# A change to a kernel

A Trainium2 kernel in raw Bass. Each change is traced through the code before it is run; then its result is given, and at the end why.

## The inputs

From the reference program:

~~~python
kernel_name = 'mk_seq_postln_d2_jaxref_r8_988a43'
~~~

The reference program's inputs, by name, type and shape:

~~~text
L0_attn_x: float32 [2, 1024, 256]
L0_attn_w_qkv: float32 [768, 256]
L0_attn_w_out: float32 [256, 256]
L0_attn_b_out: float32 [256]
L0_ffn_w_gate: int8 [256, 1024]
L0_ffn_w_up: int8 [256, 1024]
L0_ffn_w_down: int8 [1024, 256]
L0_ffn_s_gate: float32 [1024]
L0_ffn_s_up: float32 [1024]
L0_ffn_s_down: float32 [256]
L1_attn_wqkv: float32 [768, 256]
L1_attn_wg: float32 [256, 256]
L1_attn_wo: float32 [256, 256]
L1_attn_gn_weight: float32 [4]
L1_attn_gn_bias: float32 [4]
L1_ffn_gate_w: float32 [64, 256]
L1_ffn_experts_w1: float32 [64, 176, 256]
L1_ffn_experts_w2: float32 [64, 256, 176]
L1_ffn_shared_gate_up: float32 [704, 256]
L1_ffn_shared_down: float32 [256, 352]
~~~

## The kernel

This version passes the check below. Parts that the changes do not touch are left out, as marked.

~~~python
from contextlib import ExitStack
import concourse.bass as bass
from concourse import mybir
F32 = mybir.dt.float32
BF16 = mybir.dt.bfloat16
F16 = mybir.dt.float16
I8 = mybir.dt.int8
I32 = mybir.dt.int32
U32 = mybir.dt.uint32
ALU = mybir.AluOpType
ACT = mybir.ActivationFunctionType
AX = mybir.AxisListType
P = 128
BATCH, SEQ, E = 2, 1024, 256
TOK = BATCH * SEQ
KT = E // P
NT = TOK // P
CH = 512
NCH = TOK // CH
EPS = 1e-5
CREDIT = 1
H0, D0 = 16, 16
G0 = 4
GROUPS = BATCH * H0 // G0
KTS = SEQ // P
QC = SEQ // CH
PARTS = 3
PAIRS = ((0, 0), (0, 1), (1, 0), (1, 1), (0, 2), (2, 0))
STACK = len(PAIRS) * D0
ROWS = STACK + PARTS
SCALE0 = float(D0) ** -0.5
def scope(nc, ctx, tag):
    made = []
    def sb(name, shape, dt=F32):
        return ctx.enter_context(nc.sbuf_tensor(f"{tag}_{name}", shape, dt))
    def ps(name, shape=(P, CH), dt=F32):
        return ctx.enter_context(nc.psum_tensor(f"{tag}_{name}", list(shape), dt))
    def sem(name):
        made.append(nc.alloc_semaphore(f"{tag}_{name}"))
        return made[-1]
    def clear():
        if made:
            nc.clear_and_free_semaphores(made)
            nc.all_engine_barrier()
    ctx.callback(clear)
    return sb, ps, sem
def attend(nc, a, keep):
    with ExitStack() as ctx:
        sb, ps, sem = scope(nc, ctx, "attn")
        x, x_t, ident, ident_bf, o_tok = (keep[n] for n in ("x", "x_t", "ident", "ident_bf", "o_tok"))
        QT = CH // P
        QB = CH // 32
        NB = G0 * QT
        UNITS = GROUPS * QC
        STEPS = UNITS * KTS
        SCORES = UNITS * NB
        BUFS, BANKS, SLOTS = 3, 3, 6
        AHEAD = NB + 8
        LOADS = 2 * len(PAIRS)
        w_qk = sb("w_qk", [P, KT, 2 * E])
        w_v = sb("w_v", [P, KT, E])
        bias = sb("bias", [P, E])
        parts = sb("parts", [P, SLOTS, PARTS, CH], BF16)
        rest = sb("rest", [P, 2, CH])
        q_st = [sb(f"q_st{i}", [P, G0, SEQ], BF16) for i in range(BUFS)]
        k_st = [sb(f"k_st{i}", [P, G0, SEQ], BF16) for i in range(BUFS)]
        v_st = sb("v_st", [P, BATCH, KTS, H0, 2 * D0])
        probs = [sb(f"probs{i}", [P, G0, CH]) for i in range(2)]
        neg = [sb(f"neg{i}", [P, NB, KTS]) for i in range(2)]
        neg_rest = sb("neg_rest", [P, NB, KTS])
        neg_parts = sb("neg_parts", [P, NB, 32], BF16)
        neg_rows = [sb(f"neg_rows{i}", [P, CH], BF16) for i in range(2)]
        least = sb("least", [P, NB])
        gap = sb("gap", [P, NB, KTS])
# ... lines 75 to 81 stand in the diff
        st_ps = [ps(f"st{i}") for i in range(BANKS)]
        o_ps = ps("o")
        mx_ps = [ps(f"mx{i}", (P, 2 * CH)) for i in range(2)]
        loaded = [sem(f"loaded{c}") for c in range(NCH)]
        weights, v_weights, x_in, ready, biased = (sem(n) for n in (
            "weights", "v_weights", "x_in", "ready", "biased"))
        projected, high_done, rest_done, mid_done, low_done = (sem(n) for n in (
            "projected", "high_done", "rest_done", "mid_done", "low_done"))
        saved = [sem(f"saved{i}") for i in range(SLOTS)]
        v_done, v_kept = sem("v_done"), sem("v_kept")
        stack = [sem(f"stack{i}") for i in range(BUFS)]
        marked = sem("marked")
        scored, maxed = sem("scored"), sem("maxed")
        neg_chain, neg_split, neg_turned, neg_out = (sem(n) for n in (
            "neg_chain", "neg_split", "neg_turned", "neg_out"))
        neg_in = [sem(f"neg_in{i}") for i in range(2)]
        least_in, gap_in, wj_in = sem("least_in"), sem("gap_in"), sem("wj_in")
# ... lines 99 to 106 stand in the diff
        ring, slot = [], {}
        def claim(*what):
            slot[what] = len(ring)
            ring.append(what)
        def dealt(s):
            first = AHEAD + 2 * s
            return range(min(first, SCORES), min(first + 2, SCORES))
        for n in range(NB + 2):
            claim("score", n)
        claim("neg", 0)
        for n in range(NB + 2, AHEAD):
            claim("score", n)
        for s in range(STEPS):
            for n in dealt(s):
                claim("score", n)
            if s % KTS == 5 and s // KTS + 1 < UNITS:
                claim("neg", s // KTS + 1)
        block = ctx.enter_context(nc.Block())
        @block.sync
        def _(sp):
            def save(n):
                c, m = blocks[n]
                qk, half, b, cc = m // 2, m % 2, c // QC, c % QC
                sp.wait_ge(low_done, n + 1)
                for p in range(2):
                    sp.dma_start(a["parts"][2 * (2 * b + half) + p, qk, :, :, cc * CH:(cc + 1) * CH]
                                 .rearrange("a r t -> r a t"),
                                 parts[64 * p:64 * p + 64, n % SLOTS]).then_inc(saved[n % SLOTS], 16)
            def load_stack(g):
                for n in range(4 * (g // 2), 4 * (g // 2) + 4):
                    sp.wait_ge(saved[n % SLOTS], 32 * saves[n])
                if g >= BUFS:
                    sp.wait_ge(st_made, (g - BUFS + 1) * QC * KTS * G0)
                for j, (qp, kp) in enumerate(PAIRS):
                    rows = slice(D0 * j, D0 * j + D0)
                    sp.dma_start(k_st[g % BUFS][rows], a["parts"][g, 1, kp].rearrange("(h d) t -> d h t", d=D0)
                                 ).then_inc(stack[g % BUFS], 16)
                    sp.dma_start(q_st[g % BUFS][rows], a["parts"][g, 0, qp].rearrange("(h d) t -> d h t", d=D0)
                                 ).then_inc(stack[g % BUFS], 16)
            def place_neg(m):
                g, c = m // QC, m % QC
                sp.wait_ge(neg_out, m + 1)
                for h in range(G0):
                    sp.dma_start(q_st[g % BUFS][96:P, h, c * CH:(c + 1) * CH],
                                 neg_rows[m % 2][32 * h:32 * h + 32]).then_inc(neg_in[m % 2], 16)
            def place_wj(m):
                sp.wait_ge(wj_in, m + 1)
                sp.dma_start(a["wj"][m], wj[m % 2][:]).then_inc(wj_saved[m % 2], 16)
                sp.wait_ge(wj_saved[m % 2], 16 * (m // 2 + 1))
                if m >= 2:
                    sp.wait_ge(coef_in, m - 1)
                for h in range(G0):
                    sp.dma_start(wq[m % 2][32 * h:32 * h + 32].rearrange("r (t a) k -> r t a k", a=4),
                                 a["wj"][m].rearrange("(a r) (t h) k -> h r t a k", r=32, h=G0)[h]
                                 ).then_inc(wq_in[m % 2], 16)
            sp.dma_start(w_qk[:], a["w_qk"].rearrange("(k p) n -> p k n", p=P)).then_inc(weights, 16)
            for c in range(NCH):
                sp.dma_start(x_t[:, :, c * CH:(c + 1) * CH],
                             a["x_t"].rearrange("(k p) n -> p k n", p=P)[:, :, c * CH:(c + 1) * CH]
                             ).then_inc(loaded[c], 16)
            for n in range(len(blocks)):
                save(n)
                if n == 3:
                    load_stack(0)
                if n == 5:
                    load_stack(1)
                if n == 11:
                    load_stack(2)
            sp.wait_ge(ready, 10)
            for i in range(1, BUFS):
                sp.dma_start(k_st[i][STACK:P], k_st[0][STACK:P]).then_inc(marked, 16)
            sp.dma_start(x[:], a["x"].rearrange("(t p) n -> p t n", p=P)).then_inc(x_in, 16)
            sp.dma_start(bias[:], a["b_out"].partition_broadcast(P)).then_inc(x_in, 16)
            place_neg(0)
            place_wj(0)
            for m in range(1, UNITS):
                if m % QC == 1 and m >= 2 * QC - 1 and m // QC + BUFS - 1 < GROUPS:
                    load_stack(m // QC + BUFS - 1)
                place_neg(m)
                place_wj(m)
            for i in range(BUFS):
                sp.wait_ge(stack[i], 16 * LOADS * len(range(i, GROUPS, BUFS)))
        @block.gpsimd
        def _(pool):
            done = 0
            def ordered(instruction):
                nonlocal done
                instruction.then_inc(ready, 1)
                done += 1
                pool.wait_ge(ready, done)
            ordered(pool.memset(v_st[:], 1.0))
            for m in (ident_bf, ident):
                ordered(pool.memset(m[:], 0.0))
                ordered(pool.affine_select(out=m[:], in_=m[:], compare_op=ALU.not_equal, fill=1.0,
                                           base=0, pattern=[[-1, P]], channel_multiplier=1))
            ordered(pool.memset(neg_parts[:], 0.0))
            marks = k_st[0][STACK:P].rearrange("r h (j k) -> r h j k", k=P)
            ordered(pool.memset(marks, 0.0))
            for part in range(PARTS):
                ordered(pool.affine_select(out=marks, in_=marks, compare_op=ALU.not_equal, fill=1.0,
                                           base=-KTS * part, pattern=[[0, G0], [-1, KTS], [0, P]],
                                           channel_multiplier=1))
            ordered(pool.memset(keep["neg_half"][:], -0.5))
            def split_neg(m):
                now = neg[m % 2]
                part = [neg_parts[:, :, j * KTS:(j + 1) * KTS] for j in range(PARTS)]
                pool.wait_ge(maxed, m * NB + NB)
                if m:
                    pool.wait_ge(neg_turned, m)
                pool.tensor_copy(part[0], now[:]).then_inc(neg_chain, 1)
                pool.wait_ge(neg_chain, 3 * m + 1)
                pool.tensor_tensor(neg_rest[:], now[:], part[0], ALU.subtract).then_inc(neg_chain, 1)
                pool.wait_ge(neg_chain, 3 * m + 2)
                pool.tensor_copy(part[1], neg_rest[:]).then_inc(neg_chain, 1)
                pool.wait_ge(neg_chain, 3 * m + 3)
                pool.tensor_tensor(part[2], neg_rest[:], part[1], ALU.subtract).then_inc(neg_split, 1)
                pool.wait_ge(least_in, m + 1)
                if m:
                    pool.wait_ge(wj_in, m)
                pool.tensor_tensor(gap[:], least[:].unsqueeze(2).to_broadcast([P, NB, KTS]), now[:],
                                   ALU.subtract).then_inc(gap_in, 1)
# ... lines 228 to 236 stand in the diff
                pool.wait_ge(sum_chain, 3 * u + 1)
                pool.tensor_tensor(prod[:, 0:4], prod[:, 0:4], prod[:, 4:8], ALU.add).then_inc(sum_chain, 1)
# ... lines 239 to 248 stand in the diff
                    combine(u - 1)
# ... lines 250 to 255 stand in the diff
            def project(n):
                c, m = blocks[n]
                pe.wait_ge(loaded[c], 16)
                if n >= BANKS:
                    pe.wait_ge(rest_done, n - BANKS + 1)
                for k in range(KT):
                    mm = pe.matmul(st_ps[n % BANKS][:], w_qk[:, k, m * P:(m + 1) * P],
                                   x_t[:, k, c * CH:(c + 1) * CH], start=(k == 0), stop=(k == KT - 1))
                mm.then_inc(projected, 1)
            def project_v(t):
                n = len(blocks) + t
                if t < BANKS:
                    pe.wait_ge(rest_done, n - BANKS + 1)
                else:
                    pe.wait_ge(v_kept, t - BANKS + 1)
                for k in range(KT):
                    mm = pe.matmul(st_ps[n % BANKS][:, 0:E], x_t[:, k, t * P:(t + 1) * P], w_v[:, k, :],
                                   start=(k == 0), stop=(k == KT - 1))
                mm.then_inc(v_done, 1)
            def free_slot(r):
                if r >= 2:
                    kind, n = ring[r - 2]
                    pe.wait_ge(maxed if kind == "score" else neg_out, n + 1)
                return mx_ps[r % 2]
            def score(n):
                m, i = n // NB, n % NB
                g, c = m // QC, m % QC
                qt, h = i // G0, i % G0
                if i == 0 and c == 0:
                    pe.wait_ge(stack[g % BUFS], 16 * LOADS * (g // BUFS + 1))
                bank = free_slot(slot["score", n])
                q = q_st[g % BUFS][0:STACK, h, c * CH + qt * P:c * CH + (qt + 1) * P]
                for half in range(2):
                    mm = pe.matmul(bank[:, half * CH:(half + 1) * CH], q,
                                   k_st[g % BUFS][0:STACK, h, half * CH:(half + 1) * CH], start=True, stop=True)
                mm.then_inc(scored, 1)
            def turn_neg(m):
                bank = free_slot(slot["neg", m])
                pe.wait_ge(neg_split, m + 1)
                for qt in range(QT):
                    mm = pe.transpose(bank[:].bitcast(BF16)[:, qt * P:(qt + 1) * P],
                                      neg_parts[:, qt * G0:(qt + 1) * G0].rearrange("p h r -> p (h r)"), ident_bf[:])
                mm.then_inc(neg_turned, 1)
            def scores_t(s, h):
                u, kt = s // KTS, s % KTS
                g, c = u // QC, u % QC
                n = s * G0 + h
                if n >= BANKS:
                    pe.wait_ge(exp_done, n - BANKS + 1)
                pe.matmul(st_ps[n % BANKS][:], k_st[g % BUFS][:, h, kt * P:(kt + 1) * P],
                          q_st[g % BUFS][:, h, c * CH:(c + 1) * CH], start=True, stop=True).then_inc(st_made, 1)
            def pv(s):
                u, kt = s // KTS, s % KTS
                g = u // QC
                b, head = g // 4, G0 * (g % 4)
                if s:
                    pe.wait_ge(pv_kept, s)
                pe.wait_ge(exp_done, G0 * (s + 1))
                for h in range(G0):
                    mm = pe.matmul(o_ps[32 * h:32 * h + 32, :], v_st[:, b, kt, head + h], probs[s % 2][:, h],
                                   start=True, stop=True)
                mm.then_inc(pv_done, 1)
            pe.wait_ge(weights, 16)
            for n in range(len(blocks)):
                project(n)
            pe.wait_ge(v_weights, 16)
            for t in range(NT):
                project_v(t)
                score(t)
            pe.wait_ge(ready, 11)
            score(NB)
            score(NB + 1)
            turn_neg(0)
            for n in range(NB + 2, AHEAD):
                score(n)
            pe.wait_ge(v_kept, NT)
            pe.wait_ge(marked, 16 * (BUFS - 1))
            for s in range(STEPS):
                u, kt = s // KTS, s % KTS
                if kt == 0:
                    pe.wait_ge(neg_in[u % 2], 16 * G0 * (u // 2 + 1))
                deal = list(dealt(s))
                scores_t(s, 0)
                scores_t(s, 1)
                for n in deal[0:1]:
                    score(n)
                scores_t(s, 2)
                if s >= 1:
                    pv(s - 1)
                scores_t(s, 3)
                for n in deal[1:2]:
                    score(n)
                if kt == 5 and u + 1 < UNITS:
                    turn_neg(u + 1)
            pv(STEPS - 1)
        @block.scalar
        def _(act):
            act.dma_start(w_v[:], a["w_v"].rearrange("(k p) n -> p k n", p=P)).then_inc(v_weights, 16)
            for n in range(len(blocks)):
                act.wait_ge(projected, n + 1)
                if n >= SLOTS:
                    act.wait_ge(saved[n % SLOTS], 32 * saves[n - SLOTS])
                act.activation(parts[:, n % SLOTS, 0], st_ps[n % BANKS][:], ACT.Copy).then_inc(high_done, 1)
            act.wait_ge(ready, 1)
            for t in range(NT):
                act.wait_ge(v_done, t + 1)
                act.activation(v_st[:, t // KTS, t % KTS, :, 0:D0],
                               st_ps[(len(blocks) + t) % BANKS][:, 0:E].rearrange("p (h d) -> p h d", d=D0),
                               ACT.Copy).then_inc(v_kept, 1)
            def keep_neg(m):
                act.wait_ge(neg_turned, m + 1)
                if m >= 2:
                    act.wait_ge(neg_in[m % 2], 16 * G0 * (m // 2))
                act.activation(neg_rows[m % 2][:], mx_ps[slot["neg", m] % 2][:].bitcast(BF16)[:, 0:CH],
                               ACT.Copy).then_inc(neg_out, 1)
            def weigh(m):
                act.wait_ge(gap_in, m + 1)
                if m >= 2:
                    act.wait_ge(wj_saved[m % 2], 16 * (m // 2))
                act.activation(wj[m % 2][:], gap[:], ACT.Exp, scale=SCALE0).then_inc(wj_in, 1)
            keep_neg(0)
            weigh(0)
            for s in range(STEPS):
                u, kt = s // KTS, s % KTS
                if s >= 2:
                    act.wait_ge(pv_done, s - 1)
                for h in range(G0):
                    n = s * G0 + h
                    act.wait_ge(st_made, n + 1)
                    act.activation(probs[s % 2][:, h], st_ps[n % BANKS][:], ACT.Exp, scale=SCALE0).then_inc(exp_done, 1)
                    if kt == 6 and h == 0 and u + 1 < UNITS:
                        keep_neg(u + 1)
                if kt == 7 and u + 1 < UNITS:
                    weigh(u + 1)
        @block.vector
        def _(dve):
            for n in range(len(blocks)):
                dve.wait_ge(high_done, n + 1)
                dve.tensor_tensor(rest[:, n % 2], st_ps[n % BANKS][:], parts[:, n % SLOTS, 0],
                                  ALU.subtract).then_inc(rest_done, 1)
                dve.wait_ge(rest_done, n + 1)
                dve.tensor_copy(parts[:, n % SLOTS, 1], rest[:, n % 2]).then_inc(mid_done, 1)
                dve.wait_ge(mid_done, n + 1)
                dve.tensor_tensor(parts[:, n % SLOTS, 2], rest[:, n % 2], parts[:, n % SLOTS, 1],
                                  ALU.subtract).then_inc(low_done, 1)
            def reduce(n):
                m, i = n // NB, n % NB
                if i == 0 and m >= 2:
                    dve.wait_ge(gap_in, m - 1)
                dve.wait_ge(scored, n + 1)
                dve.tensor_reduce(neg[m % 2][:, i], mx_ps[slot["score", n] % 2][:].rearrange("p (j k) -> p j k", k=P),
                                  AX.X, ALU.max, negate=True).then_inc(maxed, 1)
            def find_least(m):
                dve.wait_ge(maxed, m * NB + NB)
                if m:
                    dve.wait_ge(gap_in, m)
                dve.tensor_reduce(least[:], neg[m % 2][:], AX.X, ALU.min).then_inc(least_in, 1)
            def turn_pv(s):
                u, kt = s // KTS, s % KTS
                if kt == 0 and u >= 2:
# ... lines 416 to 436 stand in the diff
            for n in range(NB, AHEAD):
                reduce(n)
            for s in range(STEPS):
                deal = list(dealt(s))
                for n in deal[0:1]:
                    reduce(n)
                if s % KTS == 4 and s // KTS + 1 < UNITS:
# ... lines 444 to 455 stand in the diff
TC = CH // P
HALVES = 2
X_SCALE = 1024.0
REST_SCALE = 16.0
def norm_parts(makers, keep, turn=True):
    sb, ps, sem = makers
    norm = dict(x=keep["x"], x_t=keep["x_t"], ident=keep["ident"], half=keep["neg_half"],
                turn_ps=[ps(f"turn{k}") for k in range(KT)] if turn else None,
                stats=sb("ln_stats", [P, NT, 6]), mv=sb("ln_mv", [P, NT, 2]),
                var=sb("ln_var", [P, NT]), rstd=sb("ln_rstd", [P, NT]))
    for name in ("summed", "stat", "aggr", "var_in", "rstd_in", "normed", "turned", "kept"):
        norm[name] = sem(name)
    return norm
def norm_add(dve, norm, t, y):
    x = norm["x"]
    return dve.tensor_tensor(x[:, t], y, x[:, t], ALU.add).then_inc(norm["summed"], 1)
def norm_measure(dve, norm, c):
    stats, mv = norm["stats"], norm["mv"]
    for t in range(c * TC, (c + 1) * TC):
        dve.wait_ge(norm["summed"], t + 1)
        dve.bn_stats(stats[:, t], norm["x"][:, t]).then_inc(norm["stat"], 1)
    for t in range(c * TC, (c + 1) * TC):
        dve.wait_ge(norm["stat"], t + 1)
        dve.bn_aggr(mv[:, t], stats[:, t]).then_inc(norm["aggr"], 1)
    dve.wait_ge(norm["aggr"], (c + 1) * TC)
    dve.tensor_scalar(norm["var"][:, c * TC:(c + 1) * TC], mv[:, c * TC:(c + 1) * TC, 1], EPS, None,
                      ALU.add).then_inc(norm["var_in"], 1)
def norm_root(pool, norm, c):
    pool.wait_ge(norm["var_in"], c + 1)
    pool.tensor_tensor(norm["rstd"][:, c * TC:(c + 1) * TC], norm["var"][:, c * TC:(c + 1) * TC],
                       norm["half"][:, 0:TC], ALU.pow).then_inc(norm["rstd_in"], 1)
def norm_scale(dve, norm, c):
    x, mv, rstd = norm["x"], norm["mv"], norm["rstd"]
    dve.wait_ge(norm["rstd_in"], c + 1)
    for t in range(c * TC, (c + 1) * TC):
        dve.tensor_scalar(x[:, t], x[:, t], mv[:, t, 0:1], rstd[:, t:t + 1],
                          ALU.subtract, ALU.mult).then_inc(norm["normed"], 1)
def norm_turn(pe, norm, c):
    if c:
        pe.wait_ge(norm["kept"], KT * c)
    for t in range(TC):
        pe.wait_ge(norm["normed"], c * TC + t + 1)
        for k in range(KT):
            mm = pe.transpose(norm["turn_ps"][k][:, t * P:(t + 1) * P],
                              norm["x"][:, c * TC + t, k * P:(k + 1) * P], norm["ident"][:])
    mm.then_inc(norm["turned"], 1)
def norm_keep(act, norm, c):
    act.wait_ge(norm["turned"], c + 1)
    for k in range(KT):
        act.activation(norm["x_t"][:, k, c * CH:(c + 1) * CH], norm["turn_ps"][k][:],
                       ACT.Copy).then_inc(norm["kept"], 1)
def project_out(nc, a, keep):
    with ExitStack() as ctx:
        sb, ps, sem = scope(nc, ctx, "out0")
        o_tok = keep["o_tok"]
        w = sb("w", [P, KT, E])
        o_t = [sb(f"o_t{i}", [P, KT, CH]) for i in range(2)]
        y_ps = [ps(f"y{i}") for i in range(2)]
        w_up, w_down, s_up, s_down = (keep[n] for n in ("w_up", "w_down", "s_up", "s_down"))
        raw_up = sb("raw_up", [P, 2, KT, INTER], I8)
        raw_down = sb("raw_down", [P, MT, E], I8)
        weights, o_turned, made = (sem(n) for n in ("weights", "o_turned", "made"))
        raw_in, scales, cast = (sem(n) for n in ("raw_in", "scales", "cast"))
        norm = norm_parts((sb, ps, sem), keep)
        block = ctx.enter_context(nc.Block())
        @block.sync
        def _(sp):
            sp.dma_start(w[:], a["w_out"].rearrange("(k p) n -> p k n", p=P)).then_inc(weights, 16)
            for j, name in enumerate(("w_gate", "w_up")):
                sp.dma_start(raw_up[:, j], a[name].bitcast(I8).rearrange("(k p) n -> p k n", p=P)).then_inc(raw_in, 16)
            sp.dma_start(raw_down[:], a["w_down"].bitcast(I8).rearrange("(k p) n -> p k n", p=P)).then_inc(raw_in, 16)
            for j, name in enumerate(("s_gate", "s_up")):
                sp.dma_start(s_up[:, j], a[name]).then_inc(scales, 16)
            sp.dma_start(s_down[:], a["s_down"].partition_broadcast(P)).then_inc(scales, 16)
            sp.wait_ge(scales, 48)
        @block.vector
        def _(dve):
            def turn(c):
                if c >= 2:
                    dve.wait_ge(made, (c - 1) * TC)
                for k in range(KT):
                    dve.transpose(o_t[c % 2][:, k],
                                  o_tok[:, KT * (c // QC) + k, c % QC * (CH // 32):(c % QC + 1) * (CH // 32)]
# ... lines 539 to 557 left out
        def _(pe):
            pe.wait_ge(weights, 16)
            for c in range(NCH + LAG):
                if c < NCH:
                    for t in range(c * TC, (c + 1) * TC):
                        pe.wait_ge(o_turned, KT * (c + 1))
                        if t >= 2:
                            pe.wait_ge(norm["summed"], t - 1)
# ... lines 566 to 581 left out
def quantised_ffn(nc, a, keep):
    with ExitStack() as ctx:
        sb, ps, sem = scope(nc, ctx, "ffn0")
# ... lines 585 to 648 left out
        def _(dve):
            def split_x(c):
# ... lines 651 to 653 left out
                dve.tensor_scalar(parts[:, 0], chunk, X_SCALE, None, ALU.mult).then_inc(split, 1)
                dve.wait_ge(split, HALVES * c + 1)
                dve.scalar_tensor_tensor(out=x_rest[:], in0=chunk, scalar=X_SCALE, in1=parts[:, 0],
                                         op0=ALU.mult, op1=ALU.subtract).then_inc(halved, 1)
                dve.wait_ge(halved, c + 1)
                dve.tensor_scalar(parts[:, 1], x_rest[:], REST_SCALE, None, ALU.mult).then_inc(split, 1)
            split_x(0)
            def close(c):
                for t in range(c * TC, (c + 1) * TC):
                    dve.wait_ge(made, t + 1)
                    if t >= 2:
                        dve.wait_ge(norm["summed"], t - 1)
                    dve.tensor_tensor(y_sb[t % 2][:], y_ps[t % 2][:, 0:E], s_down[:], ALU.mult).then_inc(scaled, 1)
# ... lines 667 to 670 left out
            for c in range(NCH + 1):
                if c < NCH:
                    for m in range(MT):
# ... lines 674 to 680 left out
                        dve.scalar_tensor_tensor(out=fused[c % 2][:, m], in0=u_ps[n % 2][:],
                                                 scalar=s_up[:, 1, m:m + 1], in1=gate[n % 2][:],
                                                 op0=ALU.mult, op1=ALU.mult).then_inc(fuse, 1)
# ... lines 684 to 705 left out
def retention(nc, a, keep):
    with ExitStack() as ctx:
        sb, ps, sem = scope(nc, ctx, "ret")
# ... lines 709 to 761 left out
        def _(pool):
# ... lines 763 to 774 left out
            for n, (c, side, m) in enumerate(rot):
                pool.wait_ge(cos_done, n + 1)
                pool.wait_ge(sin_done, n + 1)
                pool.tensor_tensor(qk_t[:, side, m, c * CH:(c + 1) * CH], part[:, n % 2], swapped[:, n % 2],
                                   ALU.add).then_inc(rot_done, 1)
            for n, (c, m) in enumerate(gates):
                pool.wait_ge(g_r, n + 1)
                pool.tensor_tensor(g_num[:, n % 2], g_num[:, n % 2], g_exp[:, n % 2], ALU.mult).then_inc(g_q, 1)
# ... lines 783 to 787 left out
        def _(pe):
# ... lines 789 to 831 left out
            for t in range(NT):
                n = t % KTS
                if t:
                    pe.wait_ge(state_in, t)
                for h in range(H1):
                    r, m = D1 * (h % 2), h // 2
                    mm = pe.matmul(banks[4 + m][r:r + D1, 0:D1], k_tok[:, t, h * D1:(h + 1) * D1],
                                   v[:, t, h * D1:(h + 1) * D1], start=(n == 0), stop=(n == KTS - 1),
# ... lines 840 to 863 left out
            for c in range(NCH + LAG):
                if c < NCH:
                    for t in range(c * TC, (c + 1) * TC):
                        b = t // KTS
                        pe.wait_ge(weighed, KT * (b + 1))
                        if t >= 2:
                            pe.wait_ge(norm["summed"], t - 1)
# ... lines 871 to 905 left out
        def _(dve):
            swap = [i ^ 1 for i in range(32)]
            for n, (c, side, m) in enumerate(rot):
# ... lines 909 to 913 left out
                dve.tensor_tensor(part[:, n % 2], banks[n % 2][:], tab[(n // 2) % 2][:, side, 0],
                                  ALU.mult).then_inc(cos_done, 1)
                dve.wait_ge(swap_done, n + 1)
                dve.tensor_tensor(swapped[:, n % 2], swapped[:, n % 2], tab[(n // 2) % 2][:, side, 1],
                                  ALU.mult).then_inc(sin_done, 1)
            def gate_parts(n):
# ... lines 920 to 926 left out
                dve.scalar_tensor_tensor(out=g_num[:, n % 2], in0=g_exp[:, n % 2], scalar=2.0, in1=g_exp[:, n % 2],
                                         op0=ALU.add, op1=ALU.mult).then_inc(g_n, 1)
                dve.wait_ge(g_n, n + 1)
                dve.tensor_scalar(g_exp[:, n % 2], g_num[:, n % 2], 2.0, None, ALU.add).then_inc(g_d, 1)
            def gate_inverse(n):
                dve.wait_ge(g_d, n + 1)
                dve.reciprocal(g_exp[:, n % 2], g_exp[:, n % 2]).then_inc(g_r, 1)
            def gate_close(n):
                c, m = gates[n]
                dve.wait_ge(g_q, n + 1)
                dve.tensor_tensor(mish[:, m, c * CH:(c + 1) * CH], mish[:, m, c * CH:(c + 1) * CH],
                                  g_num[:, n % 2], ALU.mult).then_inc(g_done, 1)
            dve.wait_ge(groot, 7)
            for t in range(NT):
# ... lines 941 to 943 left out
                for i in range(2):
                    dve.tensor_tensor(masked[t % 2][:, i], banks[i][:, 0:KT * P].rearrange("p (m t) -> p m t", m=KT),
                                      causal[:], ALU.mult).then_inc(mask_done, 1)
# ... lines 947 to 960 left out
            for b in range(BATCH):
                for m in range(KT):
                    i = b * KT + m
                    dve.wait_ge(ret_in, KTS * (b + 1))
# ... lines 965 to 973 left out
            dve.tensor_tensor(gtmp[:, 0], mean, mean, ALU.mult).then_inc(gsq, 1)
            dve.wait_ge(gsq, 1)
            dve.tensor_tensor(var, var, gtmp[:, 0], ALU.add).then_inc(gsq, 1)
# ... lines 977 to 980 left out
            dve.tensor_tensor(gtmp[:, 0], gtmp[:, 1], gtmp[:, 1], ALU.mult).then_inc(gsq, 1)
# ... lines 982 to 984 left out
            dve.tensor_scalar(gtmp[:, 2], gtmp[:, 2], 0.0, EPS, ALU.max, ALU.add).then_inc(gsq, 1)
            dve.wait_ge(gpow, 1)
            dve.wait_ge(consts, 32)
            for b in range(BATCH):
                dve.tensor_tensor(gtmp[:, 4, b * KT:(b + 1) * KT], gtmp[:, 3, b * KT:(b + 1) * KT], gn[:, 0],
                                  ALU.mult).then_inc(gsq, 1)
            dve.wait_ge(gsq, 8)
            dve.tensor_tensor(gtmp[:, 0], gtmp[:, 1], gtmp[:, 4], ALU.mult).then_inc(gsq, 1)
# ... lines 993 to 998 left out
            for b in range(BATCH):
                for m in range(KT):
                    i = b * KT + m
                    r = ret[:, m, b * SEQ:(b + 1) * SEQ]
                    dve.tensor_scalar(r, r, gtmp[:, 4, i:i + 1], gtmp[:, 5, i:i + 1], ALU.mult,
                                      ALU.add).then_inc(applied, 1)
                    dve.wait_ge(applied, i + 1)
                    dve.tensor_tensor(r, r, mish[:, m, b * SEQ:(b + 1) * SEQ], ALU.mult).then_inc(weighed, 1)
# ... lines 1007 to 1019 left out
def route(nc, a, keep):
    with ExitStack() as ctx:
        sb, ps, sem = scope(nc, ctx, "route")
# ... lines 1023 to 1037 left out
        before = sb("before", [P, P], BF16)
# ... lines 1039 to 1143 left out
        def _(dve):
# ... lines 1145 to 1160 left out
            chain(dve.tensor_tensor(expo[:], best[:, :, 0:TOP], best[:, :, 0:1].to_broadcast([P, NT, TOP]),
                                    ALU.subtract))
            dve.wait_ge(exp_in, 1)
            chain(dve.tensor_reduce(esum[:], expo[:], AX.X, ALU.add))
            chain(dve.reciprocal(esum[:], esum[:]))
            chain(dve.tensor_tensor(weight[:], expo[:], esum[:].unsqueeze(2).to_broadcast([P, NT, TOP]), ALU.mult))
            for k in range(TOP):
                op = dve.tensor_tensor(chosen[:, k], iota[:, 0:EXPERTS].unsqueeze(1).to_broadcast([P, NT, EXPERTS]),
                                       best_f[:, :, k:k + 1].to_broadcast([P, NT, EXPERTS]), ALU.is_equal)
            chain(op)
            chain(dve.tensor_copy(member[:], chosen[:, 0]))
            for k in range(1, TOP):
                chain(dve.tensor_tensor(member[:], member[:], chosen[:, k], ALU.add))
            for t in range(NT):
                chain(dve.tensor_tensor(sums[:, t + 1], sums[:, t], member[:, t], ALU.add))
            assert steps == A_VC
            dve.wait_ge(counted, 1)
            chain(dve.tensor_scalar(count_i[:, 0:1], m_ps[0:EXPERTS, 0:1], float(P - 1), None, ALU.add))
            chain(dve.tensor_single_scalar(count_i[:, 1:2], count_i[:, 0:1], 7, ALU.logical_shift_right))
            chain(dve.tensor_copy(n_tiles[:], count_i[:, 1:2].to_broadcast([EXPERTS, P])))
            dve.wait_ge(based, 1)
            chain(dve.tensor_scalar(base[:], m_ps[:, 0:EXPERTS], float(P), None, ALU.mult))
# ... lines 1183 to 1185 left out
            chain(dve.tensor_reduce(owner_f[:], past[:], AX.X, ALU.add))
# ... lines 1187 to 1189 left out
            for i in range(2):
                chain(dve.tensor_tensor(place[:, i * PER_BANK:(i + 1) * PER_BANK],
                                        l_ps[i][:].rearrange("p (t e) -> p t e", e=EXPERTS),
                                        base[:].unsqueeze(1).to_broadcast([P, PER_BANK, EXPERTS]), ALU.add))
            for k in range(TOP):
                chain(dve.tensor_tensor(pick[:], place[:], chosen[:, k], ALU.mult))
                chain(dve.tensor_reduce(slot[:, :, k], pick[:], AX.X, ALU.add))
# ... lines 1197 to 1202 left out
            for n, (t, k) in enumerate(pairs):
# ... lines 1204 to 1207 left out
                dve.tensor_scalar(hot_high[:, n % HOTS, 0], iota[:], high[:, t, k:k + 1], float(t),
                                  ALU.is_equal, ALU.mult)
                dve.tensor_scalar(hot_high[:, n % HOTS, 1], iota[:], high[:, t, k:k + 1], lane[:, 0:1],
                                  ALU.is_equal, ALU.mult).then_inc(hot_in, 1)
            dve.wait_ge(hot_used, len(pairs))
            chain(dve.tensor_scalar(tok_f[:], m_ps[:, 0:TILES], float(P), None, ALU.mult))
            chain(dve.tensor_tensor(tok_f[:], m_ps[:, TILES:2 * TILES], tok_f[:], ALU.add))
            chain(dve.tensor_copy(tok_i[:], tok_f[:]))
def experts(nc, a, keep):
    with ExitStack() as ctx:
        sb, ps, sem = scope(nc, ctx, "exp")
# ... lines 1219 to 1257 left out
        def _(pool):
            pool.sem_inc(stepped, CREDIT)
            with pool.Fori(0, TURNS) as i:
                steps = 0
                def held(semaphore, value):
# ... lines 1263 to 1265 left out
                    pool.tensor_tensor(spare[:], ident[:, 0:1], ident[:, 1:2], ALU.add).then_inc(stepped, 1)
# ... lines 1267 to 1277 left out
            pool.tensor_tensor(spare[:], ident[:, 0:1], ident[:, 1:2], ALU.add).then_inc(stepped, 1)
# ... lines 1279 to 1364 left out
def combine(nc, a, keep):
    with ExitStack() as ctx:
        sb, ps, sem = scope(nc, ctx, "comb")
# ... lines 1368 to 1407 left out
        def _(pe):
# ... lines 1409 to 1419 left out
            def shared_down(c):
                for t in range(c * TC, (c + 1) * TC):
                    if t >= 2:
                        pe.wait_ge(norm["summed"], t - 1)
# ... lines 1424 to 1443 left out
        def _(dve):
            def fuse_shared(c):
                for m, rows in enumerate(SH_TILES):
# ... lines 1447 to 1451 left out
                    dve.tensor_tensor(sh_h[c % 2][0:rows, m], u_ps[n % 2][0:rows, :], sh_gate[n % 2][0:rows],
                                      ALU.mult).then_inc(fuse, 1)
            def gather(c):
                for t in range(c * TC, (c + 1) * TC):
                    for k in range(TOP):
# ... lines 1457 to 1460 left out
                        dve.scalar_tensor_tensor(x[:, t], got[n % B][:], weight[:, t, k:k + 1], x[:, t],
                                                 ALU.mult, ALU.add).then_inc(added, 1)
# ... lines 1463 to 1476 left out
        sb, ps, sem = scope(nc, ctx, "moe")
# ... lines 1478 to 1482 left out
def program(nc, a, out, stages=9):
    with ExitStack() as ctx:
        sb, ps, sem = scope(nc, ctx, "keep")
        keep = dict(x=sb("x", [P, NT, E]), x_t=sb("x_t", [P, KT, TOK]), ident=sb("ident", [P, P]),
                    ident_bf=sb("ident_bf", [P, P], BF16), neg_half=sb("neg_half", [P, NT]))
        if stages >= 0:
            with ExitStack() as own:
                sb0 = scope(nc, own, "l0")[0]
                keep.update(o_tok=sb0("o_tok", [P, 2 * BATCH, SEQ // 32, 2 * D0]))
# ... lines 1492 to 1506 left out
        sb, ps, sem = scope(nc, ctx, "store")
# ... lines 1508 to 1515 left out
def lay_out(i):
# ... lines 1517 to 1523 left out
    w = t(np.asarray(i["L0_attn_w_out"])).reshape(KT, 2, G0, D0, E)
# ... lines 1525 to 1558 left out
def scratch(nc, a):
    a["parts"] = nc.dram_tensor("parts", (GROUPS, 2, PARTS, G0 * D0, SEQ), BF16, kind="Internal").ap()
    a["wj"] = nc.dram_tensor("wj", (GROUPS * QC, P, G0 * CH // P, KTS), F32, kind="Internal").ap()
# ... lines 1562 to 1564 left out
~~~

## The check

Each version is built for the chip and then run in the instruction-level simulator with its race detector on. The run must end, and the outputs must be finite and agree with the reference within bounds. A version can fail by a data race, a semaphore race, a deadlock, NaN or inf, wrong values, a read of memory that it has not written, or a refusal by the build. The simulator fills memory that was never written with NaN and refuses most reads of bytes that still belong to an earlier tile.

## Change 1, to the kernel above

~~~diff
--- before.py
+++ after.py
@@ -75,7 +75,7 @@
         wj = [sb(f"wj{i}", [P, NB, KTS]) for i in range(2)]
         wq = [sb(f"wq{i}", [P, QB, KTS]) for i in range(2)]
         coef = [sb(f"coef{i}", [P, QB, KTS]) for i in range(2)]
-        total = sb("total", [P, QB])
+        total = [sb(f"total{i}", [P, QB]) for i in range(2)]
         prod = sb("prod", [P, KTS, QB, D0])
         pv_t = [x_t[:].rearrange("p k n -> p (k n)").rearrange("p (k n d) -> p k n d", k=KTS, d=2 * D0),
                 sb("pv_t", [P, KTS, QB, 2 * D0])[:]]
@@ -99,8 +99,8 @@
         wj_saved = [sem(f"wj_saved{i}") for i in range(2)]
         wq_in = [sem(f"wq_in{i}") for i in range(2)]
         st_made, exp_done, pv_done, pv_kept = (sem(n) for n in ("st_made", "exp_done", "pv_done", "pv_kept"))
-        coef_chain, coef_in, sum_chain, combined = (sem(n) for n in (
-            "coef_chain", "coef_in", "sum_chain", "combined"))
+        coef_in, totalled, inverted, sum_chain, summed, combined = (sem(n) for n in (
+            "coef_in", "totalled", "inverted", "sum_chain", "summed", "combined"))
         blocks = [(2 * b + cc, 2 * side + half) for b in range(BATCH) for half in range(2)
                   for cc in range(QC) for side in range(2)]
         saves = {n: n // SLOTS + 1 for n in range(len(blocks))}
@@ -228,9 +228,9 @@
             def combine(u):
                 g, c = u // QC, u % QC
                 i, p = g // 2, g % 2
-                pool.wait_ge(coef_in, u + 1)
                 if u:
                     pool.wait_ge(combined, u)
+                pool.wait_ge(coef_in, u + 1)
                 pool.tensor_tensor(prod[:], pv_t[u % 2][:, :, :, 0:D0],
                                    coef[u % 2][:].rearrange("p n k -> p k n").unsqueeze(3)
                                    .to_broadcast([P, KTS, QB, D0]), ALU.mult).then_inc(sum_chain, 1)
@@ -239,10 +239,21 @@
                 pool.wait_ge(sum_chain, 3 * u + 2)
                 pool.tensor_tensor(prod[:, 0:2], prod[:, 0:2], prod[:, 2:4], ALU.add).then_inc(sum_chain, 1)
                 pool.wait_ge(sum_chain, 3 * u + 3)
-                pool.tensor_tensor(o_tok[:, i, c * QB:(c + 1) * QB, D0 * p:D0 * p + D0], prod[:, 0], prod[:, 1],
-                                   ALU.add).then_inc(combined, 1)
+                pool.tensor_tensor(prod[:, 0], prod[:, 0], prod[:, 1], ALU.add).then_inc(summed, 1)
+                pool.wait_ge(summed, u + 1)
+                pool.wait_ge(inverted, u + 1)
+                pool.tensor_tensor(o_tok[:, i, c * QB:(c + 1) * QB, D0 * p:D0 * p + D0], prod[:, 0],
+                                   total[u % 2][:].unsqueeze(2).to_broadcast([P, QB, D0]),
+                                   ALU.mult).then_inc(combined, 1)
+            def weigh_sums(u):
+                pool.wait_ge(pv_kept, (u + 1) * KTS)
+                pool.wait_ge(wq_in[u % 2], 16 * G0 * (u // 2 + 1))
+                pool.tensor_tensor(coef[u % 2][:], wq[u % 2][:], pv_t[u % 2][:, :, :, D0].rearrange("p k n -> p n k"),
+                                   ALU.mult).then_inc(coef_in, 1)
             split_neg(0)
             for u in range(UNITS):
+                if u >= 1:
+                    weigh_sums(u - 1)
                 if u + 1 < UNITS:
                     split_neg(u + 1)
                 if u >= 1:
@@ -250,6 +261,7 @@
                 if u == 0:
                     pool.wait_ge(x_in, 32)
                 pool.tensor_tensor(x[:, u], x[:, u], bias[:], ALU.add).then_inc(biased, 1)
+            weigh_sums(UNITS - 1)
             combine(UNITS - 1)
         @block.tensor
         def _(pe):
@@ -416,21 +428,13 @@
                     dve.wait_ge(combined, u - 1)
                 dve.wait_ge(pv_done, s + 1)
                 dve.transpose(pv_t[u % 2][:, kt].rearrange("p n d -> p (n d)"), o_ps[:]).then_inc(pv_kept, 1)
-            def coefficients(u):
-                now = coef[u % 2]
-                dve.wait_ge(pv_kept, (u + 1) * KTS)
-                dve.wait_ge(wq_in[u % 2], 16 * G0 * (u // 2 + 1))
+            def invert_total(u):
+                dve.wait_ge(coef_in, u + 1)
                 if u >= 2:
                     dve.wait_ge(combined, u - 1)
-                dve.tensor_tensor(now[:], wq[u % 2][:], pv_t[u % 2][:, :, :, D0].rearrange("p k n -> p n k"),
-                                  ALU.mult).then_inc(coef_chain, 1)
-                dve.wait_ge(coef_chain, 3 * u + 1)
-                dve.tensor_reduce(total[:], now[:], AX.X, ALU.add).then_inc(coef_chain, 1)
-                dve.wait_ge(coef_chain, 3 * u + 2)
-                dve.reciprocal(total[:], total[:]).then_inc(coef_chain, 1)
-                dve.wait_ge(coef_chain, 3 * u + 3)
-                dve.tensor_tensor(now[:], now[:], total[:].unsqueeze(2).to_broadcast([P, QB, KTS]),
-                                  ALU.mult).then_inc(coef_in, 1)
+                dve.tensor_reduce(total[u % 2][:], coef[u % 2][:], AX.X, ALU.add).then_inc(totalled, 1)
+                dve.wait_ge(totalled, u + 1)
+                dve.reciprocal(total[u % 2][:], total[u % 2][:]).then_inc(inverted, 1)
             for n in range(NB):
                 reduce(n)
             find_least(0)
@@ -444,12 +448,12 @@
                     find_least(s // KTS + 1)
                 if s >= 1:
                     turn_pv(s - 1)
-                if s >= KTS and s % KTS == 1:
-                    coefficients(s // KTS - 1)
+                if s >= KTS and s % KTS == 3:
+                    invert_total(s // KTS - 1)
                 for n in deal[1:2]:
                     reduce(n)
             turn_pv(STEPS - 1)
-            coefficients(UNITS - 1)
+            invert_total(UNITS - 1)
 INTER = 1024
 MT = INTER // P
 LAG = 1
~~~

### Trace

1. The diff by hunk.
   - Hunk 1: `total` becomes two buffers `[P, QB]`.
   - Hunk 2: `coef_chain` is dropped. `totalled`, `inverted` and `summed` are new.
   - Hunk 3: in `combine`, the waits on `coef_in` and `combined` swap places.
   - Hunk 4: the last add of `combine` now writes `prod[:, 0]`, and a multiply by `total[u % 2]` writes `o_tok`. `weigh_sums(u)` on gpsimd writes `coef[u % 2]`, and `weigh_sums(u - 1)` is called before `split_neg(u + 1)`.
   - Hunk 5: `weigh_sums(UNITS - 1)` precedes the last `combine`.
   - Hunk 6: `coefficients` on the vector engine becomes `invert_total`, which reads `coef` and writes `total`.
   - Hunk 7: the call moves from `s % KTS == 1` to `== 3`, with one more after the loop.

2. Sizes. GROUPS = 8, QC = 2, UNITS = 16, KTS = 8, STEPS = 128, NB = 16, QB = 16, AHEAD = 24. Step s deals scores 24+2s and 25+2s.

3. Arithmetic. Before, `coef` was wq·l / total, then summed against pv. Now prod is the sum over k of pv·wq·l, and the result is multiplied by 1/total. The two are algebraically equal. `gap` is least minus neg, hence at most 0, so its exponential is at most 1 and the unnormalised product gains no overflow route. The tree leaves the sum of two slices in `prod[:, 0:2]`; the new add folds them into slice 0. All of these are F32 tensors, so only rounding changes.

4. Do the shapes and engines fit? `wq[u % 2][:]` is [P,16,8], and `pv_t[..., D0]` rearranged is [P,16,8] too. `total` unsqueezed and broadcast is [P,16,16], like `prod[:, 0]` and the `o_tok` slice. Everything gpsimd touches is SBUF (`pv_t` is either `x_t` or its own `sb`), and `o_ps` is still read only by `dve.transpose`. Legal.

5. Space per partition. The attention buffers: w_qk 4096, w_v 2048, bias 1024, parts 18432, rest 4096, q_st and k_st 49152, v_st 32768, probs 16384, neg 1024, neg_rest 512, neg_parts 1024, neg_rows 2048, least 64, gap 512, wj, wq and coef 3072, total 128, prod 8192, pv_t 16384. That is 160960. The kept ones: x 16384, x_t 16384, ident 512, ident_bf 256, neg_half 64, o_tok 16384, in all 49984. The sum is 210944 against about 208 KiB, which is about 1,900 bytes spare. Growth is 64 bytes. Lines 1492 to 1506 are left out; the visible sum fits.

6. Reads of `pv_t` and `wq` in `weigh_sums(u)`. The removed vector code waited on `pv_kept` (u+1)·8 and `wq_in`; both waits moved along: `pool.wait_ge(pv_kept, (u + 1) * KTS)` and `pool.wait_ge(wq_in[u % 2], 16 * G0 * (u // 2 + 1))`. For u = 0 these are 8 and 64; for u = 15, 128 and 512. Four DMAs of 16 give 64 per unit. Could unit u+2's DMAs fill this count early? `place_wj(u+2)` first waits `coef_in` for u+1, raised by this very multiply after it read `wq`. So full counts are unambiguous and `wq` is not overwritten early.

7. Who may still read `coef[u % 2]` when `weigh_sums(u)` rewrites it? The readers are the first multiply of `combine(u-2)` and the vector reduce of u-2. For u = 2: gpsimd has already passed `combine(1)`, which waits `combined` ≥ 1. `combine(0)`'s last op waited `inverted` ≥ 1, and that reciprocal waited `totalled` ≥ 1. Both readers are finished. Generally `combine(u-1)` waits `combined` ≥ u-1, which covers u-2. The Trainium skill's GPSIMD page warns that consecutive Pool instructions are no barrier between the cores; here each dependence carries a semaphore wait.

8. `prod` and the same-engine chain. `sum_chain` still rises three times per unit, and the waits 3u+1, 3u+2, 3u+3 match. The new in-place add follows 3u+3, and `pool.wait_ge(summed, u + 1)` precedes the multiply that reads it. The next unit's first write to `prod` waits `combined` ≥ u+1. Swapping that wait with `coef_in` changes only the order of two conditions, both required before the multiply.

9. `total`. The reduce for u needs `coef_in` u+1; the reciprocal needs `totalled` u+1, as the skill's VectorE page requires, since DRAIN does not protect a read-after-write. `combine(u)` reads after `inverted` u+1. Rewriting in unit u+2 waits `combined` ≥ u+1, so after the read. The vector reduce and the gpsimd multiply both only read `coef[u % 2]` at the same time, which is no conflict.

10. `pv_t` reuse: `turn_pv` with kt == 0 and u ≥ 2 waits `combined` ≥ u-1. `combine(u-2)` waited on its `coef_in`, so `weigh_sums(u-2)` also finished reading. Buffer 0 aliasing `x_t` keeps its earlier guard through `pv_done`, unchanged.

11. Deadlock, first trip. gpsimd at u = 1 stands in `weigh_sums(0)` until `pv_kept` = 8, which `turn_pv(7)` gives at vector step 8. PE needs `neg_split` 3 for `turn_neg(2)` only at step 13. Vector steps up to 8 need from gpsimd only `gap_in` 1 (reduce(32), step 4, and `find_least(1)`); reached. `wq_in[0]` comes from `place_wj(0)`, which needs `weigh(0)` only. At vector step 11 `invert_total(0)` needs `coef_in` 1, then reduce(47) follows, step 12 waits `gap_in` 2, available from `split_neg(1)`, and gives `least_in` 3. `split_neg(2)` runs, then `combine(0)` with `inverted` already 1. At step 17 `turn_pv(16)` needs `combined` 1. No cycle.

12. Middle trip, general u. `invert_total(u)` at step 8u+11 needs `weigh_sums(u)`. That stands behind `split_neg(u+1)`, whose last score 16u+31 is reduced at step 8u+3 and whose `least_in` comes at 8u+4, and behind `combine(u-1)`, whose `inverted` u comes at 8u+3. Both are earlier on the vector queue. `place_wj(u)` waits `coef_in` ≥ u-1 from `weigh_sums(u-2)`, earlier still; for odd u, `load_stack` waits `st_made` only for groups already finished, u = 3 needing 64 = steps 0 to 15. `turn_neg(u+1)` at PE step 8u+5 needs `split_neg(u+1)`, behind `weigh_sums(u-1)`, which needs `pv_kept` 8u, reached at vector step 8u. It closes.

13. Last trip. gpsimd at u = 15 does `weigh_sums(14)` and `combine(14)`; `inverted` 15 comes at step 123. `turn_pv(127)` gives `pv_kept` 128, `weigh_sums(15)` gives `coef_in` 16, `invert_total(15)` follows with `combined` 14 already met, then `combine(15)`. All counts are attained.

14. Semaphores. Each new one has a single incrementing engine, and its increments are separated by waits (`coef_in` is waited for in `combine` before the next `weigh_sums`). `coef_chain` had no other printed user. The net rise is two in about fifty here.

15. Weighing. The riskiest new access is gpsimd rewriting `coef[u % 2]` while the vector reduce of u-2 could read it. `pool.wait_ge(inverted, u + 1)` inside `combine`, followed by the next unit's `pool.wait_ge(combined, u)`, closes it. The new gpsimd stall ahead of `split_neg` resolves at earlier steps. The forecast is a pass.

Verdict before the run: it passes the check (chance of passing: 92 in 100).

### Result

The version passed the check. It also gave the right result on a Trainium2 chip.

## Why change 1 passed

A near version deadlocked:

~~~text
DeadlockException: Deadlock detected!
simulate(): machine quiescent with 26 timeline(s) still parked — deadlock:
  core 0 I-1382: parked on SemWait { wait: SyncWait { sync_type: semaphore, id: 127, ant_name: Some("attn_maxed"), wait_mode: sem_ge_imm, wait_value: Some(48), wait_reg: None }, receive_overhead_ns: 29 }
  core 0 I-183: parked on SemWait { wait: SyncWait { sync_type: semaphore, id: 131, ant_name: Some("attn_neg_out"), wait_mode: sem_ge_imm, wait_value: Some(3), wait_reg: None }, receive_overhead_ns: 0 }
[cut]
~~~

From that version to this one:

~~~diff
--- before.py
+++ after.py
@@ -253,8 +253,9 @@
             split_neg(0)
             for u in range(UNITS):
+                if u >= 1:
+                    weigh_sums(u - 1)
                 if u + 1 < UNITS:
                     split_neg(u + 1)
                 if u >= 1:
-                    weigh_sums(u - 1)
                     combine(u - 1)
                 if u == 0:
~~~

The easiest place to break is the queue order on gpsimd. At vector step 11 the code calls `invert_total(0)`, which opens with `dve.wait_ge(coef_in, u + 1)`. Only afterwards does it reach `reduce(47)`, the second score dealt in that step. `split_neg(2)` opens with `pool.wait_ge(maxed, m * NB + NB)`, which is 48, and `reduce(47)` supplies that count.

Here `weigh_sums(u - 1)` precedes `split_neg(u + 1)`. `weigh_sums(0)` needs `pv_kept` 8, given at vector step 8, and `wq_in[0]` 64. So `coef_in` 1 arrives before gpsimd stops for 48. The vector engine then passes step 11 and releases `split_neg(2)`.

The near version placed `weigh_sums(u - 1)` after `split_neg(u + 1)`. Gpsimd waited for 48, the vector engine for `coef_in` 1, and each increment lay behind the other's wait. The message shows a wait for `attn_maxed` at 48 without naming the engine: `split_neg(2)` on gpsimd waits for that count, and so does `free_slot` for `score(49)` on the tensor engine, so both park for want of `reduce(47)`. `attn_neg_out` at 3 is a consequence: `keep_neg(2)` cannot run without `turn_neg(2)`, which needs that split. The visible part of the message does not show the vector wait.

The deciding rule comes from the code: each engine meets its waits in program order, so an increment queued behind an unmet wait never comes. `combine(u - 1)` can stay after the split because its result is first needed by `turn_pv(16)`, at step 17.

The trace in hindsight. The forecast was right. Step 11 decided it: it has `weigh_sums(0)` waiting on `pv_kept` 8, `invert_total(0)` at vector step 11 on `coef_in` 1, then `reduce(47)`, then `split_neg(2)`. Step 12 carries this to general u with steps 8u+3, 8u+4 and 8u+11, which recount correctly. Step 15 ranks the rewrite of `coef[u % 2]` first, while the near run shows the gpsimd order to be the tighter place; its closing waits are nevertheless real. Step 5 rested partly on left-out lines 1492 to 1506; the passing build settles that the space fits.

To carry over. When work moves from one engine's queue to another's, find the wait that consumes its result and the increments queued behind that wait. Check that no instruction ahead of the moved work needs one of those increments, as `split_neg(2)` needs `reduce(47)` here.
